# A change to a kernel

A Trainium2 kernel in raw Bass. Each change is traced through the code before it is run; then its result is given, and at the end why.

## The inputs

From the reference program:

~~~python
kernel_name = 'mk_decoder_postln_d1_seqx_r4_4de6a4'
~~~

The reference program's inputs, by name, type and shape:

~~~text
x: float32 [4, 512, 512]
itok_BxS_13_99985: int32 [4, 512]
ctx_2048: float32 [4, 512, 512]
L0_attn_Wq: float32 [512, 512]
L0_attn_Wk: float32 [512, 512]
L0_attn_Wv: float32 [512, 512]
L0_attn_Wo: float32 [512, 512]
L0_attn_Wg1: float32 [512, 32]
L0_attn_Wg2: float32 [32, 512]
L0_attn_norm_weight: float32 [512]
L0_ffn_gate_weight: float32 [128, 512]
L0_ffn_gate_up_proj: float32 [48, 384, 512]
L0_ffn_down_proj: float32 [48, 512, 192]
L0_ffn_old_to_new: int32 [128]
~~~

## The kernel

This version passes the check below. Parts that the changes do not touch are left out, as marked.

~~~python
from contextlib import ExitStack
import numpy as np
import concourse.bass as bass
from concourse import mybir
F32 = mybir.dt.float32
F32R = mybir.dt.float32r
BF16 = mybir.dt.bfloat16
F16 = mybir.dt.float16
I32 = mybir.dt.int32
U32 = mybir.dt.uint32
ALU = mybir.AluOpType
ACT = mybir.ActivationFunctionType
AX = mybir.AxisListType
P = 128
D = 512
KC = D // P
NB, SEQ = 4, 512
CH = SEQ // P
TOK = NB * SEQ
NT = TOK // P
H, HD = 16, 32
G = D // P
HG = P // HD
RANK = 32
LN_EPS, RMS_EPS = 1e-5, 1e-6
E1 = 4
VOCAB = 25000
PER = VOCAB // E1
SLOT_T = NT + E1 - 1
SLOTS = SLOT_T * P
W_PARTS = 7
OLD, E2, TOPK = 128, 48, 8
HALF_D = D // 2
FI = 192
CAP = 192
# ... lines 36 to 41 stand in the diff
ROW = D + E2
PIECES = [(j, j + 2) for j in range(0, NT - 2, 2)] + [(NT - 2, NT - 1), (NT - 1, NT)]
LAST = len(PIECES)
SPARE = 2 * P
ARENA = 75 * 256
HALVES = (slice(0, KC // 2), slice(KC // 2, KC))
NEG = -1e30
TAKEN = -3e38
ATTN_PACK = [("eye", P, (P,)), ("cos", P, (CH, HD)), ("sin", P, (CH, HD)), ("dk", P, (H,)), ("lam", P, (G,)), ("nw", P, (KC,)),
             ("dq", P, (G, P)), ("block", P, (P,)), ("wg1", P, (KC, RANK)), ("heads", P, (HD,))]
SORT_PACK = [("before", P, (P,)), ("ids", P, (NT,)), ("tile_no", P, (SLOT_T,)), ("n_iota", P, (E2,)),
             ("ab_iota", P, (NA + NBB,)), ("place_no", HALF, (2 * GE,)), ("diag8", GE * NA, (GE,)),
             ("row_ids", P, (NT,)), ("spread", GE * NA, (HALF,)), ("own_b", HALF, (NBB // 2,))]
def pack_rows(arrays, parts):
    out = np.zeros((P, sum(int(np.prod(shape)) for _, _, shape in parts)), np.float32)
    at = 0
    for name, rows, shape in parts:
        n = int(np.prod(shape))
# ... lines 60 to 97 left out
def build(nc, d):
    with ExitStack() as ctx:
        def sb(name, shape, dt=F32):
            return ctx.enter_context(nc.sbuf_tensor(name, shape, dt))
        def sem(name):
            return ctx.enter_context(nc.semaphore(name))
        def sem2(name):
            return [sem(name + "_even"), sem(name + "_odd")]
# ... lines 106 to 136 left out
        y2_d = nc.dram_tensor("y2_rows", (TOK + SPARE, D), F32, kind="Internal").ap()
# ... lines 138 to 140 left out
        before, ids, tile_no, n_iota, ab_iota, place_no, diag8, row_ids, spread, own_b = unpack("sort_pack", SORT_PACK)
        raw = sb("raw", [P, 4, KC, D])
# ... lines 143 to 261 left out
        raw_flat = raw[:, :, :, :].rearrange("p e k n -> p (e k n)")
        y2_all = raw_flat.rearrange("p (j n) -> p j n", n=D)
        with ExitStack() as until_c:
            w_hi = until_c.enter_context(nc.sbuf_tensor("w_hi", [P, 4, KC, D], F32R))
            w_lo = until_c.enter_context(nc.sbuf_tensor("w_lo", [P, 4, KC, D], F32R))
# ... lines 267 to 282 left out
        w_high = sem("w_high"); w_split = sem("w_split"); x_high = sem("x_high"); x_split = sem("x_split")
        o_high = sem("o_high")
        xT_in = sem2("xT_in")
        x_in = sem2("x_in")
# ... lines 287 to 298 left out
        add_made = sem("add_made"); add_cut = sem("add_cut"); st_decayed = sem("st_decayed"); st_new = sem("st_new")
        o_made = sem("o_made"); o_gated = sem("o_gated"); squared = sem("squared"); ms_made = sem("ms_made"); ms_copied = sem("ms_copied"); ms_turned = sem("ms_turned")
        ms_plus = sem("ms_plus"); rms_made = sem("rms_made"); o_normed = sem("o_normed")
        r_spread = sem("r_spread"); r_turned = sem("r_turned"); oT_copied = sem("oT_copied"); wo_made = sem("wo_made")
        r1_made = sem("r1_made"); stat_made = sem("stat_made"); mv_made = sem("mv_made")
        ve_made = sem("ve_made"); rstd_made = sem("rstd_made"); x1_made = sem("x1_made"); x1_kept = sem2("x1_kept")
        slot_token_in = sem("slot_token_in"); x1_got = sem2("x1_got")
        xg1_turned = sem("xg1_turned"); xg1_copied = sem("xg1_copied"); s_made = sem("s_made")
        s_silu = sem("s_silu"); h1_made = sem("h1_made"); h1_turned = sem("h1_turned"); h1_copied = sem("h1_copied")
        y1_made = sem("y1_made"); r2_made = sem("r2_made")
        x2_made = sem("x2_made")
        x2_turned = sem("x2_turned"); x2T_copied = sem("x2T_copied"); lg_made = sem("lg_made")
        router_v = sem("router_v"); rstep = sem("weights_v"); es_made = sem("es_made"); routed = sem("routed"); x2_kept = sem2("x2_kept")
        pick_v = sem("pick_v"); flagged = sem("flagged"); flags_kept = sem2("flags_kept")
        flags_in = sem("flags_in"); tab_v = sem("tab_v"); pos_made = sem("pos_made"); hot_made = sem("hot_made")
        tab_made = sem("tab_made"); tab_spread = sem("tab_spread"); place_made = sem("place_made")
        c_half = sem("c_half"); tstep = sem("place_v"); hot_parts = sem("hot_parts")
        tab_masked = sem("tab_masked"); tab_step = sem("tab_step"); passed = sem("passed")
        got = [sem("got_" + str(i)) for i in range(4)]; c_turned = sem2("c_turned"); c_copied = sem("c_copied"); w_copied = sem2("w_copied")
        gu_made = sem2("gu_made"); g_made = sem("g_made"); h_made = sem("h_made")
        dn_made = sem2("dn_made"); dn_split = sem2("dn_split"); dn_high = sem("dn_high"); h_high = sem("h_high"); h_split = sem("h_split"); y_scaled = sem2("y_scaled"); y_added = sem2("y_added"); y_seeded = sem2("y_seeded"); y_cleared = sem("y_cleared")
        r3_too = sem("r3_too"); r3_made = sem("r3_made"); y2_in = sem("y2_in")
        y_in = [sem("y_in_" + str(i)) for i in range(3)]; shift_made = sem("shift_made")
        out_made = sem("out_made"); out_kept = sem("out_kept")
        def tiles_of_a(eng, step, upto=CH):
            for c in range(2):
                step(0, c, c == 0, False)
            with eng.Fori(0, NB - 1) as i:
                for c in range(2, CH):
                    step(i, c, False, False)
                for c in range(2):
                    step(i + 1, c, False, False)
            for c in range(2, upto):
                step(NB - 1, c, False, c == CH - 1)
        def split_ahead(b, c):
            return not (isinstance(b, int) and b == NB - 1 and c >= 2)
        def next_of(b, c):
            return (b, c + 1) if c < CH - 1 else (b + 1, 0)
        def last_of(b, c):
            return (b, c - 1) if c else (b - 1, CH - 1)
        def at_least(eng, s, n):
            if not (isinstance(n, int) and n <= 0):
                eng.wait_ge(s, n)
# ... lines 342 to 345 left out
        def is_first(n):
            return isinstance(n, int) and n == 0
# ... lines 348 to 377 left out
        def _(sp):
            sp.dma_start(xT[:, 0], d["xT"][0]).then_inc(xT_in[0], 16)
            for i, half in enumerate(HALVES):
                sp.dma_start(raw[:, 2, half], d["wqkv"][:, 2, half]).then_inc(weights_in[i], 16)
            sp.dma_start(tok_i[:, :], d["tok"]).then_inc(sort_in, 16)
            sp.dma_start(whole(packs["sort_pack"]), d["sort_pack"]).then_inc(sort_in, 16)
            for n in range(2):
                for i, half in enumerate(HALVES):
                    sp.dma_start(raw[:, n, half], d["wqkv"][:, n, half]).then_inc(weights_in[2 * (n + 1) + i], 16)
# ... lines 387 to 392 left out
            sp.dma_start(raw[:, 3], d["wo"]).then_inc(wo_in, 16)
# ... lines 394 to 400 left out
            def spare_rows():
                for k in range(2):
# ... lines 403 to 407 left out
                    sp.dma_start(y2_d[r:r + P, :], zero[:, :]).then_inc(rows_cleared, 16)
# ... lines 409 to 412 left out
            def a_tile(b, c, first, last):
# ... lines 414 to 418 left out
                sp.dma_start(y2_d[bass.ds(P * t, P), :], zero[:, :]).then_inc(y_cleared, 16)
                if isinstance(t, int) and t == 1:
                    spare_rows()
                    sp.wait_ge(w_split, W_PARTS)
                    sp.dma_start(whole(raw), d["ctxw"]).then_inc(ctx_in, 16)
# ... lines 424 to 434 left out
                sp.dma_start(wdn_rest[slot], d["dn"][bass.ds(n, 1), P:FI, :].rearrange("a p h -> (a p) h")).then_inc(weights_in[slot], 16)
            sp.wait_ge(x1_got[0], 32)
            sp.wait_ge(w_split, W_PARTS + E1)
            for n in range(4):
                load_expert(n, n)
            sp.wait_ge(flags_kept[0], 16 * (SLOT_T - SLOT_T // 2))
            sp.wait_ge(flags_kept[1], 16 * (SLOT_T // 2))
            sp.dma_start(whole(flag_rows), flags_d[0:TOK, :].rearrange("(p j) n -> p j n", j=NT)).then_inc(flags_in, 16)
            sp.wait_ge(y1_made, SLOT_T)
            sp.wait_ge(s_made, 2 * SLOT_T)
            for n in range(4, RING):
                load_expert(n, n)
            with sp.Fori(0, E2 // RING - 1) as i:
                for m in range(RING):
                    sp.wait_ge(gu_made[m % 2], (RING // 2) * i + m // 2 + 1)
                    sp.wait_ge(dn_split[m % 2], (RING // 2) * i + m // 2 + 1)
                    load_expert(RING * i + m + RING, m)
            for p in range(2):
# ... lines 453 to 460 stand in the diff
            sp.wait_ge(place_made, NG + 2)
            for p in range(2):
                sp.wait_ge(y_added[p], 32 * (E2 // 2))
            for q in range(LAST):
                at_least(sp, y_in[q % 3], 16 * (q // 3))
                sp.dma_start(y_all[:, slice(*PIECES[q]), :], rows_of(y_d, q)).then_inc(y_in[q % 3], 16)
            for q in range(LAST):
                sp.wait_ge(out_made, q + 1)
                sp.dma_start(rows_of(d["out"], q), y_all[:, slice(*PIECES[q]), :]).then_inc(out_kept, 16)
            sp.wait_ge(out_kept, 16 * LAST)
        @block.tensor
        def _(pe):
            def three_passes(out, a_hi, a_lo, b_hi, b_lo, low=None, between=None):
                for i, (lhs, rhs) in enumerate(((a_hi, b_hi), (a_hi, b_lo), (a_lo, b_hi))):
                    if low and i == 2:
                        pe.wait_ge(*low)
                    for k in range(KC):
                        m = pe.matmul(out, lhs[:, k, :], rhs[:, k, :], start=(i == 0 and k == 0), stop=(i == 2 and k == KC - 1))
# ... lines 479 to 481 left out
            def project(n, made, read, times, b, c, between=None):
# ... lines 483 to 485 left out
                three_passes(ps[:, PX, :], x_hi, x_lo, w_hi[:, n], w_lo[:, n], between=between).then_inc(made, 1)
# ... lines 487 to 518 left out
            def project_o(b, c, now, cuts, between=None):
                t = 4 * b + c
                pe.wait_ge(o_high, t + 1)
                at_least(pe, w_split, W_PARTS)
# ... lines 523 to 525 left out
                three_passes(ps[:, PM, :], o_hi, o_lo, w_hi[:, 3], w_lo[:, 3], (oT_copied, t + 1), between).then_inc(wo_made, 1)
            def keep_warm(bank, times):
                for _ in range(times):
                    pe.matmul(ps[:, bank, 0:2 * P], ones[:, :], zero[:, 0:2 * P], start=True, stop=True)
# ... lines 530 to 617 left out
            def first_project(n, part, bank, made):
                for i, (lhs, rhs) in enumerate(((x_hi, w_hi[:, n]), (x_hi, w_lo[:, n]), (x_lo, w_hi[:, n]))):
                    for k in range(KC):
                        if i < 2 and k % 2 == 0:
                            pe.wait_ge((w_high, w_split)[i], part + k // 2 + 1)
# ... lines 623 to 647 left out
            keep_warm(PM, 4)
# ... lines 649 to 654 left out
            keep_warm(PM, 4)
# ... lines 656 to 659 left out
            keep_warm(PT, 4)
            project_o(b, c, t, 3 * NB)
            keep_warm(PT, 24)
            BT, BS, BH, BY, BX, BL = 0, 1, 3, 4, 6, (7, 5)
# ... lines 664 to 673 left out
            def up(j, p, k):
# ... lines 675 to 677 left out
                for half in range(2):
                    cols = slice(half * HALF_D, (half + 1) * HALF_D)
                    three_passes(ps[:, BS + half, 0:HALF_D], x_hi, x_lo, expert_part(w_hi, e)[:, :, cols], expert_part(w_lo, e)[:, :, cols],
                                 (xg1_copied, 2 * k + p + 1)).then_inc(s_made, 1)
            def turn_h(p, k, half):
                pe.wait_ge(h1_made, 2 * (2 * k + p) + half + 1)
                at_least(pe, h1_copied, 2 * k + p)
                for q in range(half * KC // 2, (half + 1) * KC // 2):
                    m = pe.transpose(ps[:, BH, q * P:(q + 1) * P], h1[:, q * P:(q + 1) * P], eye[:, :])
# ... lines 687 to 700 left out
            def b_tile(j, p, k, left, place):
# ... lines 702 to 708 left out
                if not is_first(j):
# ... lines 710 to 712 left out
                three_passes(ps[:, BY, :], o_hi, o_lo, expert_part(w_hi, e), expert_part(w_lo, e),
# ... lines 714 to 719 left out
            pe.wait_ge(w_split, W_PARTS + E1)
# ... lines 721 to 724 left out
            keep_warm(BH, 3)
            turn_x2((SLOT_T - 1) % 2, (SLOT_T - 1) // 2, (SLOT_T - 1) % 4)
            route((SLOT_T - 1) % 2, (SLOT_T - 1) // 2)
            keep_warm(BH, 15)
            def ahead_of(ns, bank, made):
                pe.wait_ge(tab_v, 2 * made)
                pe.matmul(ps[:, bank, ns], before_b[:, :], sel_so_far[:, ns, NT - 1], start=True, stop=True).then_inc(pos_made, 1)
            def table(done, n0=0, size=GE):
                pe.wait_ge(hot_made, done + 1)
                at_least(pe, tab_masked, done)
                for j in range(NT):
                    m = pe.matmul(ps[0:size * NA, 6, 0:size * NBB], hot_id[:, j, n0:n0 + size].rearrange("p n a -> p (n a)"),
                                  hot_b[:, j, n0:n0 + size].rearrange("p n b -> p (n b)"), start=(j == 0), stop=(j == NT - 1))
                m.then_inc(tab_made, 1)
            def spread_table(done, size=GE):
                pe.wait_ge(tab_masked, done + 1)
                at_least(pe, place_made, done)
                pe.matmul(ps[0:HALF, 7, 0:size * NBB], spread[0:size * NA, :], tab[0:size * NA, 0:size, :].rearrange("r n b -> r (n b)"),
                          start=True, stop=True).then_inc(tab_spread, 1)
            def between(g, m):
                if m == 6:
                    table(g + 3)
                if m == 7:
                    spread_table(g + 3)
# ... lines 749 to 761 stand in the diff
            CT, CG, CY = 0, 2, 4
            def c_turn(p, k, place, lap):
                pe.wait_ge(got[place], 32 * (lap + 1))
                at_least(pe, c_copied, 2 * (2 * k + p))
                for q in range(KC):
                    for h in range(2):
                        o = (q % 2) * CAP + h * HALF
                        m = pe.transpose(ps[:, CT + q // 2, o:o + HALF], xg[:, place, h, q * P:(q + 1) * P], eye[0:HALF, 0:HALF])
                m.then_inc(c_turned[p], 1)
            def c_up(p, k, slot, turn):
                pe.wait_ge(*weights_of(slot, turn))
                pe.wait_ge(c_copied, 2 * (2 * k + p + 1))
                at_least(pe, h_made, 2 * (2 * k + p))
                for part in range(3):
                    out = ps[:, CG, part * CAP:(part + 1) * CAP] if part < 2 else ps[:, CG + 1, 0:CAP]
                    for q in range(KC):
                        m = pe.matmul(out, wgu[slot][:, q, part * P:(part + 1) * P], xgT[:, p, q, :], start=(q == 0), stop=(q == KC - 1))
                m.then_inc(gu_made[p], 1)
# ... lines 780 to 791 left out
            def c_expert(n, p, k, left, slot, turn):
                first, last = is_first(n), left == 0
# ... lines 794 to 799 left out
            keep_warm(CG + 1, 2)
# ... lines 801 to 803 left out
        def _(act):
# ... lines 805 to 874 left out
            def high_wo():
                act.wait_ge(wo_in, 16)
                act.wait_ge(attn_in, 16)
                for k in range(KC):
                    m = act.activation(w_hi[:, 3, k, :], raw[:, 3, k, :], ACT.Copy, scale=nw[:, k:k + 1])
                m.then_inc(w_high, 1)
            def high_ctx(e):
                act.activation(w_hi[:, e], raw[:, e], ACT.Copy).then_inc(w_high, 1)
# ... lines 883 to 885 left out
            for at, n in enumerate((2, 0, 1)):
                for i, half in enumerate(HALVES):
                    act.wait_ge(weights_in[2 * at + i], 16)
                    act.activation(w_hi[:, n, half], raw[:, n, half], ACT.Copy).then_inc(w_high, 1)
# ... lines 890 to 913 left out
            BT, BS, BH, BX = 0, 1, 3, 6
# ... lines 915 to 930 left out
            def b_tile(j, p, k, left, place):
                act.wait_ge(h1_turned, 2 * k + p + 1)
                at_least(act, y1_made, 2 * k + p)
                act.activation(whole(o_hi).rearrange("p k t -> p (k t)"), ps[:, BH, :], ACT.Copy).then_inc(o_high, 1)
                if left:
                    high_x1(*after_it(p, k))
                if is_later(j):
                    exps(p, k - 1)
                if not is_first(j):
                    copy_x2(*before_it(p, k))
                if left:
                    front(*after_it(p, k))
            high_x1(0, 0)
            front(0, 0)
            slot_tiles(act, b_tile)
            exps((SLOT_T - 2) % 2, (SLOT_T - 2) // 2)
            copy_x2((SLOT_T - 1) % 2, (SLOT_T - 1) // 2)
            exps((SLOT_T - 1) % 2, (SLOT_T - 1) // 2)
            CT, CG, CY = 0, 2, 4
            def copy_x(p, k):
                act.wait_ge(c_turned[p], k + 1)
                act.activation(xgT[:, p, 0:2, :], ps[:, CT, 0:2 * CAP].rearrange("p (q s) -> p q s", q=2), ACT.Copy)\
                   .then_inc(c_copied, 1)
            def scale_y(p, k):
# ... lines 955 to 960 stand in the diff
                act.wait_ge(*weights_of(slot, turn))
                at_least(act, dn_made[p], k)
                act.activation(wdn_hi[p][:, 0, :], wdn[slot], ACT.Copy)
                act.activation(wdn_hi[p][0:P // 2, 1, :], wdn_rest[slot], ACT.Copy)
                act.activation(wdn_hi[p][P // 2:P, 1, :], wdn_rest[slot], ACT.Copy).then_inc(dn_high, 1)
                act.wait_ge(gu_made[p], k + 1)
                at_least(act, h_made, 2 * (2 * k + p))
                act.activation(g_a[:, :], ps[:, CG, 0:CAP], ACT.Silu).then_inc(g_made, 1)
                act.activation(g_c[P // 2:P, :], ps[0:P // 2, CG + 1, 0:CAP], ACT.Silu).then_inc(g_made, 1)
                if not last:
                    copy_x(1 - p, k + p)
                act.wait_ge(h_made, 2 * (2 * k + p + 1))
                act.activation(ha_hi[:, p, :], h_a[:, p, :], ACT.Copy)
                act.activation(hc[0:P // 2, p, :], h_c[P // 2:P, p, :], ACT.Copy)
                act.activation(hc_hi[P // 2:P, p, :], h_c[P // 2:P, p, :], ACT.Copy).then_inc(h_high, 1)
                if not first:
# ... lines 977 to 984 stand in the diff
            for q in range(LAST):
                act.wait_ge(shift_made, q + 1)
                for j in range(*PIECES[q]):
                    m = act.activation(y_all[:, j, :], y_all[:, j, :], ACT.Identity, bias=shift3[:, j:j + 1], scale=rstd3[:, j:j + 1])
                m.then_inc(out_made, 1)
        @block.vector
        def _(dve):
            dve.memset(ones[:, :], 1.0).then_inc(setup, 1)
            dve.memset(zero[:, :], 0.0).then_inc(zeroed, 1)
            def sort_tokens():
                dve.wait_ge(sort_in, 32)
                dve.tensor_copy(tok_f[:, :], tok_i[:, :]).then_inc(sort_v, 1)
                dve.wait_ge(sort_v, 1)
                for e in range(E1 - 1):
                    m = dve.tensor_scalar(ge[:, e, :], tok_f[:, :], float(PER * (e + 1)), None, ALU.is_ge)
                m.then_inc(sort_v, 1)
                dve.wait_ge(sort_v, 2)
                dve.tensor_scalar(onehot[:, 0, :], ge[:, 0, :], -1.0, 1.0, ALU.mult, ALU.add)
                dve.tensor_tensor(onehot[:, 1:E1 - 1, :], ge[:, 0:E1 - 2, :], ge[:, 1:E1 - 1, :], ALU.subtract)
                dve.tensor_copy(onehot[:, E1 - 1, :], ge[:, E1 - 2, :]).then_inc(sort_v, 1)
            def place_tokens():
# ... lines 1006 to 1019 left out
                dve.tensor_tensor(whole(rank), whole(rank), whole(total), ALU.subtract).then_inc(sort_v, 1)
# ... lines 1021 to 1023 left out
                dve.tensor_tensor(start[:, :], tiles_cum[:, :], tiles[:, :], ALU.subtract).then_inc(sort_v, 1)
# ... lines 1025 to 1086 left out
            def norm_o(b, c):
                t = 4 * b + c
                dve.wait_ge(r_turned, t + 1)
                at_least(dve, oT_copied, t)
                dve.tensor_tensor(whole(normed), ps[:, PX, :].rearrange("p (g t) -> p g t", g=G), whole(gated), ALU.mult).then_inc(o_normed, 1)
            def low_o(b, c):
# ... lines 1093 to 1095 left out
                dve.tensor_tensor(whole(o_lo), whole(normed), whole(o_hi).bitcast(F32), ALU.subtract).then_inc(oT_copied, 1)
# ... lines 1097 to 1108 left out
            def finish_x1(b, c):
# ... lines 1110 to 1112 left out
                dve.tensor_scalar(x1o[:, c % 2, :], r1[:, :], mv1[:, 0:1], rstd1[:, 0:1], ALU.subtract, ALU.mult).then_inc(x1_made, 1)
# ... lines 1114 to 1127 left out
            def a_tile(b, c, first, last):
# ... lines 1129 to 1139 left out
                if not first:
                    norm_o(*last_of(b, c))
# ... lines 1142 to 1158 left out
                for which in range(2):
                    turns(bn, cn, which)
                    rotated_sum(bn, cn, which)
                if split_ahead(b, c):
                    low_x(*next_of(bn, cn))
                gate_o(t)
                if not first:
                    layer_norm1(*last_of(b, c))
                if first:
                    low_wo()
                    pick_rows()
            def low_x(b, c):
                t = 4 * b + c
                dve.wait_ge(x_high, t + 1)
                dve.tensor_tensor(whole(x_lo), xT[:, c % 2], whole(x_hi).bitcast(F32), ALU.subtract).then_inc(x_split, 1)
            def low_wo():
                dve.wait_ge(w_high, W_PARTS)
                for k in range(KC):
# ... lines 1177 to 1187 stand in the diff
                    dve.wait_ge(w_high, 2 * i + h + 1)
                    dve.tensor_tensor(w_lo[:, n, half], raw[:, n, half], w_hi[:, n, half].bitcast(F32), ALU.subtract).then_inc(w_split, 1)
            sort_tokens()
            dve.wait_ge(attn_in, 16)
            turns(0, 0, 0)
            rotated_sum(0, 0, 0)
            low_x(0, 1)
            turns(0, 0, 1)
            rotated_sum(0, 0, 1)
            dve.wait_ge(late_in, 16 * (KC + 2))
            tiles_of_a(dve, a_tile, CH - 1)
            b, c, t = NB - 1, CH - 1, NT - 1
            decay_q(t)
            finish_x1(b, c - 2)
# ... lines 1202 to 1215 stand in the diff
            finish_x1(b, c)
            low_ctx(2)
            low_ctx(E1 - 1)
            BT, BS, BH, BY, BL = 0, 1, 3, 4, (7, 5)
            def hidden(p, k, half):
                n = 2 * (2 * k + p) + half
                cols = slice(half * HALF_D, (half + 1) * HALF_D)
                dve.wait_ge(s_silu, n + 1)
                at_least(dve, h1_turned, 2 * k + p)
                dve.tensor_tensor(h1[:, cols], ps[:, BS + half, 0:HALF_D], s_act[:, cols], ALU.mult).then_inc(h1_made, 1)
            def route(p, k):
                j = 2 * k + p
                v0 = 4 * j
                dve.wait_ge(lg_made, 2 * k + p + 1)
                dve.tensor_tensor(logits[:, :], ps[:, BL[p], 0:E2], kept_bias[:, :], ALU.add).then_inc(router_v, 1)
                dve.wait_ge(router_v, v0 + 1)
                settle(dve)
                dve.max(top8[:, :], logits[:, :]).then_inc(router_v, 1)
# ... lines 1234 to 1237 left out
            def low_h(p, k):
                dve.wait_ge(o_high, NT + 2 * k + p + 1)
                dve.tensor_tensor(whole(o_lo).rearrange("p k t -> p (k t)"), ps[:, BH, :],
                                  whole(o_hi).bitcast(F32).rearrange("p k t -> p (k t)"), ALU.subtract).then_inc(h1_copied, 1)
            def low_x1(p, k):
                dve.wait_ge(x_high, NT + 2 * k + p + 1)
                dve.tensor_tensor(whole(x_lo).rearrange("p k t -> p (k t)"), ps[:, BT, :],
                                  whole(x_hi).bitcast(F32).rearrange("p k t -> p (k t)"), ALU.subtract).then_inc(xg1_copied, 1)
# ... lines 1246 to 1267 left out
            def b_tile(j, p, k, left, place):
# ... lines 1269 to 1290 left out
                at_least(dve, y_seeded[p], 16 * (k - 1))
                dve.tensor_scalar(x2o[:, place, 0:D], r2[:, :], mv2[:, 0:1], rstd2[:, 0:1], ALU.subtract, ALU.mult).then_inc(x2_made, 1)
# ... lines 1293 to 1299 left out
            def mask_table(done, size=GE):
                dve.wait_ge(tab_made, done + 1)
                at_least(dve, tab_spread, done)
                dve.tensor_tensor(tab[0:size * NA, 0:size, :], ps[0:size * NA, 6, 0:size * NBB].rearrange("r (n b) -> r n b", n=size),
                                  diag8[0:size * NA, 0:size].unsqueeze(2).to_broadcast([size * NA, size, NBB]), ALU.mult).then_inc(tab_masked, 1)
            def cut_table(done, n0, size=GE):
                dve.wait_ge(tab_spread, done + 1)
                dve.tensor_tensor(own[:, 0:size, :].rearrange("r n (b h) -> r n b h", h=2),
                                  ps[0:HALF, 7, 0:size * NBB].rearrange("r (n b h) -> r n b h", n=size, h=2),
                                  own_b[:, :].unsqueeze(1).unsqueeze(3).to_broadcast([HALF, size, NBB // 2, 2]), ALU.mult).then_inc(tab_step, 1)
                dve.wait_ge(tab_step, 3 * done + 1)
                dve.tensor_reduce(at_place[:, 0:2 * size].rearrange("r (n h) -> r n h", h=2),
                                  own[:, 0:size, :].rearrange("r n (b h) -> r n h b", h=2), AX.X, ALU.add).then_inc(tab_step, 1)
                dve.wait_ge(tab_step, 3 * done + 2)
                dve.scalar_tensor_tensor(spare_place[:, 0:2 * size], at_place[:, 0:2 * size], 0.0, place_no[:, 0:2 * size],
                                         ALU.is_equal, ALU.mult).then_inc(tab_step, 1)
                dve.wait_ge(tab_step, 3 * done + 3)
                dve.scalar_tensor_tensor(place_token[:, bass.ds(2 * n0, 2 * size)], at_place[:, 0:2 * size], float(TOK), spare_place[:, 0:2 * size],
                                         ALU.add, ALU.add).then_inc(place_made, 1)
# ... lines 1319 to 1347 left out
            def one_hots_b(g, n0=0, size=GE, halves=(0, 1)):
                for half in halves:
                    js = slice(half * NT // 2, (half + 1) * NT // 2)
                    shape = [P, NT // 2, size, NBB]
                    dve.tensor_tensor(hot_b[:, js, n0:n0 + size, :], part_of(b_h, g, n0, size)[:, js].unsqueeze(3).to_broadcast(shape),
                                      ab_h[:, NA:NA + NBB].unsqueeze(1).unsqueeze(1).to_broadcast(shape), ALU.is_equal)
            def one_hots_a(g, n0=0, size=GE):
                shape = [P, NT, size, NA]
                dve.tensor_tensor(hot_a[:, :, n0:n0 + size, :], part_of(a_h, g, n0, size).unsqueeze(3).to_broadcast(shape),
                                  ab_h[:, 0:NA].unsqueeze(1).unsqueeze(1).to_broadcast(shape), ALU.is_equal).then_inc(hot_parts, 1)
            def hot_ids(done, n0=0, size=GE):
                dve.wait_ge(hot_parts, done + 1)
                dve.tensor_tensor(hot_id[:, :, n0:n0 + size, :].rearrange("p j n a -> p j (n a)"),
                                  hot_a[:, :, n0:n0 + size, :].rearrange("p j n a -> p j (n a)"),
                                  ids_h[:, :].unsqueeze(2).to_broadcast([P, NT, size * NA]), ALU.mult).then_inc(hot_made, 1)
            def between(g, m):
                if m == 0:
                    dve.wait_ge(tab_made, g + 3)
                    one_hots_b(g + 2, halves=(0,))
                if m == 1:
                    one_hots_b(g + 2, halves=(1,))
                if m == 2:
                    one_hots_a(g + 2)
                if m == 5:
                    hot_ids(g + 3)
                if m == 6:
                    mask_table(g + 3)
                if m == 7:
                    cut_table(g + 3, (g + 2) * GE)
            first, second = slice(0, GE), slice(GE, E2)
# ... lines 1378 to 1394 stand in the diff
            def copy_x(p, k):
                dve.wait_ge(c_turned[p], k + 1)
                dve.tensor_copy(xgT[:, p, 2:4, :], ps[:, CT + 1, 0:2 * CAP].rearrange("p (q s) -> p q s", q=2))\
                   .then_inc(c_copied, 1)
            def keep_w(n, p, k, place):
                dve.wait_ge(c_turned[p], k + 1)
                at_least(dve, y_scaled[p], 2 * k)
                dve.tensor_copy(w_col[:, p, :], xg[:, place, :, bass.ds(n + D, 1)].rearrange("p h a -> p (h a)")).then_inc(w_copied[p], 1)
            def scale_y(p, k):
# ... lines 1404 to 1409 stand in the diff
                dve.wait_ge(dn_high, 2 * k + p + 1)
                dve.tensor_tensor(wdn_lo[p][:, 0, :], wdn[slot], wdn_hi[p][:, 0, :].bitcast(F32), ALU.subtract)
                dve.tensor_tensor(wdn_lo[p][LO, 1, :], wdn_rest[slot], wdn_hi[p][rest_rows[slot], 1, :].bitcast(F32), ALU.subtract)\
                   .then_inc(dn_split[p], 1)
                dve.wait_ge(g_made, 2 * (2 * k + p) + 1)
                at_least(dve, dn_made[p], k)
                dve.tensor_tensor(h_a[:, p, :], ps[:, CG, CAP:2 * CAP], g_a[:, :], ALU.mult).then_inc(h_made, 1)
                dve.wait_ge(g_made, 2 * (2 * k + p) + 2)
                dve.tensor_tensor(h_c[HI, p, :], ps[HI, CG + 1, 0:CAP], g_c[HI, :], ALU.mult).then_inc(h_made, 1)
                if not last:
                    copy_x(1 - p, k + p)
                dve.wait_ge(h_high, 2 * k + p + 1)
                dve.tensor_tensor(ha_lo[:, p, :], h_a[:, p, :], ha_hi[:, p, :].bitcast(F32), ALU.subtract)
                dve.tensor_tensor(hc[HI, p, :], h_c[HI, p, :], hc_hi[HI, p, :].bitcast(F32), ALU.subtract).then_inc(h_split, 1)
                if not first:
# ... lines 1425 to 1432 stand in the diff
            one_hots_b(1)
            one_hots_a(1)
            experts(dve, c_expert, between)
            scale_y(1, E2 // 2 - 1)
            def shift_of(q):
                js = slice(*PIECES[q])
                dve.wait_ge(rstd_made, NT + SLOT_T + q + 1)
# ... lines 1440 to 1446 stand in the diff
                if hi - lo == 2:
                    dve.wait_ge(r3_too, q + 1)
                for j in range(lo, hi):
                    m = dve.bn_stats(stat3[:, j, :], y_all[:, j, :])
                m.then_inc(stat_made, 1)
                dve.wait_ge(stat_made, NT + SLOT_T + q + 1)
                for j in range(lo, hi):
                    m = dve.bn_aggr(mv3[:, j, :], stat3[:, j, :])
                m.then_inc(mv_made, 1)
                dve.wait_ge(mv_made, NT + SLOT_T + q + 1)
                settle(dve)
                dve.tensor_scalar(ve3[:, lo:hi], mv3[:, lo:hi, 1], LN_EPS, None, ALU.add).then_inc(ve_made, 1)
                if q:
                    shift_of(q - 1)
            shift_of(LAST - 1)
        @block.gpsimd
        def _(pool):
            pool.memset(minus_half[:, :], -0.5).then_inc(setup, 1)
# ... lines 1465 to 1530 left out
            def seed_y(j, p, k, place):
                at_least(pool, y_seeded[p], 16 * k)
                pool.wait_ge(x2_made, 2 * k + p + 1)
                settle(pool)
                pool.indirect_dma_start(out=y_d, out_offset=bass.IndirectOffsetOnAxis(ap=slot_token[:, j:j + 1].bitcast(U32), axis=0),
                                        in_=x2o[:, place, 0:D], in_offset=None).then_inc(y_seeded[p], 16)
# ... lines 1537 to 1542 left out
            def b_tile(j, p, k, left, place):
                if left == 2:
                    gather(j + 2, p, k + 1, (place + 2) % 4)
                pool.wait_ge(mv_made, NT + 2 * k + p + 1)
                settle(pool)
                pool.tensor_scalar(ve2[:, :], mv2[:, 1:2], 1.0, LN_EPS, ALU.mult, ALU.add).then_inc(ve_made, 1)
                pool.wait_ge(ve_made, NT + 2 * k + p + 1)
                pool.tensor_tensor(rstd2[:, :], ve2[:, :], minus_half[:, 0:1], ALU.pow).then_inc(rstd_made, 1)
                if is_later(j):
                    scatter_flags(j - 2, p, k - 1, (place - 2) % 4)
                    if left:
                        scatter_x2(j - 2, p, k - 1, (place - 2) % 4)
                        seed_y(j - 2, p, k - 1, (place - 2) % 4)
            pool.wait_ge(slot_token_in, 16)
            pool.wait_ge(rows_cleared, 4 * 16 * SPARE // P)
            pool.wait_ge(x1_kept[0], 16 * (NT // 2 + 1))
            pool.wait_ge(x1_kept[1], 16 * (NT // 2 + 1))
            gather(0, 0, 0, 0)
            gather(1, 1, 0, 1)
            for j in range(SLOT_T):
                b_tile(j, j % 2, j // 2, min(SLOT_T - 1 - j, 2), j % 4)
            def tile_of(j):
# ... lines 1565 to 1571 stand in the diff
            def c_gather(n):
                p, k, place = n % 2, n // 2, n % 4
                at_least(pool, w_copied[p], k - 1)
                at_least(pool, c_turned[p], k - 1)
                at_least(pool, got[place], 32 * (n // 4))
                settle(pool)
                for h in range(2):
                    pool.indirect_dma_start(out=xg[:, place, h, :], out_offset=None, in_=x2_d,
                                            in_offset=bass.IndirectOffsetOnAxis(ap=place_token[:, 2 * n + h:2 * n + h + 1].bitcast(U32), axis=0))\
                        .then_inc(got[place], 16)
            def c_scatter(n, p, k):
                at_least(pool, y_added[p], 32 * k)
                if n > DUAL:
                    pool.wait_ge(y_added[1 - p], 32 * (k + p))
                pool.wait_ge(y_scaled[p], 2 * (k + 1))
                settle(pool)
                for h in range(2):
                    pool.indirect_dma_start(out=y2_d if p and n < DUAL else y_d, out_offset=bass.IndirectOffsetOnAxis(ap=place_token[:, 2 * n + h:2 * n + h + 1].bitcast(U32), axis=0),
                                            in_=ye[:, p, h, :], in_offset=None, compute_op=ALU.add).then_inc(y_added[p], 16)
# ... lines 1591 to 1616 stand in the diff
            for q, (lo, hi) in enumerate(PIECES):
                if q + 1 < LAST and PIECES[q + 1][1] - PIECES[q + 1][0] == 2:
                    last_sum(q + 1)
                pool.wait_ge(ve_made, NT + SLOT_T + q + 1)
                settle(pool)
                pool.tensor_tensor(rstd3[:, lo:hi], ve3[:, lo:hi], minus_half[:, 0:hi - lo], ALU.pow).then_inc(rstd_made, 1)
def kernel(**inputs):
    import concourse.bacc as bacc
    from concourse.bass_utils import run_bass_kernel_spmd as run
    a = {k: np.asarray(v) for k, v in inputs.items()}
    x = a["x"].reshape(TOK, D)
    def rows(w):
        return w.reshape(KC, P, -1).transpose(1, 0, 2)
    gu = a["L0_ffn_gate_up_proj"]
    gu = np.concatenate([gu[:, 0:P], gu[:, FI:FI + P], gu[:, P:FI], gu[:, FI + P:]], 1)
    arrays = {
        "x": x,
        "xT": x.reshape(NT, P, KC, P).transpose(0, 3, 2, 1),
# ... lines 1635 to 1656 left out
~~~

## The check

Each version is built for the chip and then run in the instruction-level simulator with its race detector on. The run must end, and the outputs must be finite and agree with the reference within bounds. A version can fail by a data race, a semaphore race, a deadlock, NaN or inf, wrong values, a read of memory that it has not written, or a refusal by the build. The simulator fills memory that was never written with NaN and refuses most reads of bytes that still belong to an earlier tile.

## Change 1, to the kernel above

~~~diff
--- before.py
+++ after.py
@@ -36,6 +36,7 @@
 HALF = CAP // 2
 NA, NBB = 12, 16
 GE = 8
+FIRST = 2
 RING = 8
 DUAL = 42
 NG = E2 // GE
@@ -453,8 +454,9 @@
                 sp.wait_ge(gu_made[p], (E2 - 4) // 2)
                 sp.wait_ge(dn_split[p], (E2 - 4) // 2)
             sp.wait_ge(y_added[1], 32 * (DUAL // 2))
-            for q in range(4):
-                sp.dma_start(y2_all[:, 4 * q:4 * (q + 1), :], y2_d[4 * q * P:4 * (q + 1) * P, :].rearrange("(j p) n -> p j n", p=P)).then_inc(y2_in, 16)
+            for q in range(NT // 2):
+                at_least(sp, y2_in, 16 * (q - 1))
+                sp.dma_start(y2_all[:, 2 * q:2 * (q + 1), :], y2_d[2 * q * P:2 * (q + 1) * P, :].rearrange("(j p) n -> p j n", p=P)).then_inc(y2_in, 16)
             def rows_of(rows_d, q):
                 lo, hi = PIECES[q]
                 return rows_d[lo * P:hi * P, :].rearrange("(j p) n -> p j n", p=P)
@@ -749,13 +751,13 @@
             first, second = slice(0, GE), slice(GE, E2)
             pe.wait_ge(c_half, 2)
             ahead_of(first, 0, 1)
-            keep_warm(BH, 8)
-            table(0, 0, GE // 2)
-            spread_table(0, GE // 2)
+            keep_warm(BH, 6)
+            table(0, 0, FIRST)
+            spread_table(0, FIRST)
+            keep_warm(BH, 4)
+            table(1, FIRST, GE - FIRST)
             keep_warm(BH, 2)
-            table(1, GE // 2, GE // 2)
-            keep_warm(BH, 2)
-            spread_table(1, GE // 2)
+            spread_table(1, GE - FIRST)
             ahead_of(second, 1, 2)
             keep_warm(BH, 3)
             pe.wait_ge(tstep, 7)
@@ -955,6 +957,9 @@
                 act.wait_ge(dn_made[p], k + 1)
                 act.wait_ge(w_copied[p], k + 1)
                 at_least(act, y_added[p], 32 * k)
+                if is_first(k):
+                    act.wait_ge(y_seeded[0], 16 * (SLOT_T - SLOT_T // 2))
+                    act.wait_ge(y_seeded[1], 16 * (SLOT_T // 2))
                 act.activation(ye[:, p, 0, :], ps[0:HALF, CY, :], ACT.Copy, scale=w_col[:, p, 0:1]).then_inc(y_scaled[p], 1)
             def c_expert(n, p, k, left, slot, turn):
                 first, last = is_first(n), left == 0
@@ -977,8 +982,6 @@
                     scale_y(1 - p, k - (1 - p))
             for p in range(2):
                 act.activation(wdn_lo[p][P // 2:P, 1, :], zero[P // 2:P, :], ACT.Copy)
-            act.wait_ge(y_seeded[0], 16 * (SLOT_T - SLOT_T // 2))
-            act.wait_ge(y_seeded[1], 16 * (SLOT_T // 2))
             copy_x(0, 0)
             experts(act, c_expert)
             scale_y(1, E2 // 2 - 1)
@@ -1177,11 +1180,12 @@
                     m = dve.scalar_tensor_tensor(w_lo[:, 3, k, :], raw[:, 3, k, :], nw[:, k:k + 1], w_hi[:, 3, k, :].bitcast(F32),
                                                  ALU.mult, ALU.subtract)
                 m.then_inc(w_split, 1)
-            def low_part(n):
-                return dve.tensor_tensor(w_lo[:, n], raw[:, n], w_hi[:, n].bitcast(F32), ALU.subtract)
-            def low_ctx(e):
+            def low_ctx(e, halves=(0, 1)):
                 dve.wait_ge(w_high, W_PARTS + e + 1)
-                low_part(e).then_inc(w_split, 1)
+                for h in halves:
+                    m = dve.tensor_tensor(w_lo[:, e, HALVES[h]], raw[:, e, HALVES[h]], w_hi[:, e, HALVES[h]].bitcast(F32), ALU.subtract)
+                if h:
+                    m.then_inc(w_split, 1)
             low_x(0, 0)
             for i, n in enumerate((2, 0, 1)):
                 for h, half in enumerate(HALVES):
@@ -1202,14 +1206,15 @@
             plus_eps(b, c - 1)
             mask(t)
             norm_o(b, c - 1)
+            low_ctx(0, (0,))
             gate_o(t)
             low_o(b, c - 1)
+            low_ctx(0, (1,))
             plus_eps(b, c)
             dve.wait_ge(rms_made, t + 1)
+            norm_o(b, c)
             layer_norm1(b, c - 1)
-            norm_o(b, c)
             low_o(b, c)
-            low_ctx(0)
             low_ctx(1)
             finish_x1(b, c - 1)
             layer_norm1(b, c)
@@ -1378,17 +1383,18 @@
             dve.wait_ge(flags_in, 16)
             so_far(first, 0)
             places(first, 0, 0)
-            one_hots_b(0, 0, GE // 2)
-            one_hots_a(0, 0, GE // 2)
-            hot_ids(0, 0, GE // 2)
-            one_hots_b(0, GE // 2, GE // 2)
-            mask_table(0, GE // 2)
-            one_hots_a(0, GE // 2, GE // 2)
-            cut_table(0, 0, GE // 2)
-            hot_ids(1, GE // 2, GE // 2)
+            one_hots_b(0, 0, FIRST)
+            one_hots_a(0, 0, FIRST)
+            hot_ids(0, 0, FIRST)
+            one_hots_b(0, FIRST, GE - FIRST, (0,))
+            mask_table(0, FIRST)
+            cut_table(0, 0, FIRST)
+            one_hots_b(0, FIRST, GE - FIRST, (1,))
+            one_hots_a(0, FIRST, GE - FIRST)
+            hot_ids(1, FIRST, GE - FIRST)
             so_far(second, 2)
-            mask_table(1, GE // 2)
-            cut_table(1, GE // 2, GE // 2)
+            mask_table(1, GE - FIRST)
+            cut_table(1, FIRST, GE - FIRST)
             places(second, 1, 6)
             CT, CG, CY = 0, 2, 4
             LO, HI = slice(0, P // 2), slice(P // 2, P)
@@ -1404,6 +1410,9 @@
                 dve.wait_ge(dn_made[p], k + 1)
                 dve.wait_ge(w_copied[p], k + 1)
                 at_least(dve, y_added[p], 32 * k)
+                if is_first(k):
+                    dve.wait_ge(y_seeded[0], 16 * (SLOT_T - SLOT_T // 2))
+                    dve.wait_ge(y_seeded[1], 16 * (SLOT_T // 2))
                 dve.tensor_scalar(ye[:, p, 1, :], ps[0:HALF, CY + 1, :], w_col[:, p, 1:2], None, ALU.mult).then_inc(y_scaled[p], 1)
             def c_expert(n, p, k, left, slot, turn):
                 first, last = is_first(n), left == 0
@@ -1425,8 +1434,6 @@
                     scale_y(1 - p, k - (1 - p))
                 if not last:
                     keep_w(n + 1, 1 - p, k + p, (slot + 1) % 4)
-            dve.wait_ge(y_seeded[0], 16 * (SLOT_T - SLOT_T // 2))
-            dve.wait_ge(y_seeded[1], 16 * (SLOT_T // 2))
             copy_x(0, 0)
             keep_w(0, 0, 0, 0)
             dve.wait_ge(tab_made, 2)
@@ -1440,7 +1447,7 @@
                 dve.scalar_tensor_tensor(shift3[:, js], mv3[:, js, 0], -1.0, rstd3[:, js], ALU.mult, ALU.mult).then_inc(shift_made, 1)
             for q in range(LAST):
                 dve.wait_ge(y_in[q % 3], 16 * (q // 3 + 1))
-                dve.wait_ge(y2_in, 16 * 4)
+                dve.wait_ge(y2_in, 16 * (NT // 2))
                 lo, hi = PIECES[q]
                 dve.tensor_tensor(y_all[:, lo, :], y_all[:, lo, :], y2_all[:, lo, :], ALU.add).then_inc(r3_made, 1)
                 dve.wait_ge(r3_made, q + 1)
@@ -1565,7 +1572,6 @@
                 return j, j % 2, j // 2, j % 4
             scatter_flags(*tile_of(SLOT_T - 2))
             scatter_x2(*tile_of(SLOT_T - 3))
-            seed_y(*tile_of(SLOT_T - 3))
             scatter_flags(*tile_of(SLOT_T - 1))
             for j in (SLOT_T - 2, SLOT_T - 1):
                 scatter_x2(*tile_of(j))
@@ -1591,26 +1597,27 @@
             pool.wait_ge(x2_kept[0], 16 * (SLOT_T - SLOT_T // 2))
             pool.wait_ge(x2_kept[1], 16 * (SLOT_T // 2))
             pool.wait_ge(place_made, 1)
-            for n in range(3):
+            for n in range(FIRST):
                 c_gather(n)
-            for j in (SLOT_T - 2, SLOT_T - 1):
+            for j in (SLOT_T - 3, SLOT_T - 2, SLOT_T - 1):
                 seed_y(*tile_of(j))
-            pool.wait_ge(y_cleared, 16 * NT)
-            pool.wait_ge(y_seeded[0], 16 * (SLOT_T - SLOT_T // 2))
-            pool.wait_ge(y_seeded[1], 16 * (SLOT_T // 2))
+            pool.wait_ge(place_made, 2)
+            c_gather(2)
             for n in range(E2):
                 if n + 3 < E2:
-                    if n + 3 == GE // 2:
-                        pool.wait_ge(place_made, 2)
                     if (n + 3) % GE == 0:
                         pool.wait_ge(place_made, (n + 3) // GE + 2)
                     c_gather(n + 3)
+                if n == 1:
+                    pool.wait_ge(y_cleared, 16 * NT)
+                    pool.wait_ge(y_seeded[0], 16 * (SLOT_T - SLOT_T // 2))
+                    pool.wait_ge(y_seeded[1], 16 * (SLOT_T // 2))
                 if n:
                     c_scatter(n - 1, *before_it(n % 2, n // 2))
             c_scatter(E2 - 1, 1, E2 // 2 - 1)
             def last_sum(q):
                 pool.wait_ge(y_in[q % 3], 16 * (q // 3 + 1))
-                pool.wait_ge(y2_in, 16 * 4)
+                pool.wait_ge(y2_in, 16 * (NT // 2))
                 j = PIECES[q][0] + 1
                 pool.tensor_tensor(y_all[:, j, :], y_all[:, j, :], y2_all[:, j, :], ALU.add).then_inc(r3_too, 1)
             last_sum(0)
~~~

### Trace

1. The diff, hunk by hunk.
 - A constant `FIRST = 2` is added.
 - SP replaces four `y2_d` loads with eight two-tile loads on the one semaphore `y2_in`, with a wait `at_least(sp, y2_in, 16 * (q - 1))` before each.
 - PE splits the first table 2+6 instead of 4+4 (banks 6 and 7, `tab_made`, `tab_spread`) and moves the warm-up matmuls in bank 3.
 - ACT and DVE move their `y_seeded` waits into `scale_y` under `is_first(k)`.
 - DVE cuts `low_ctx` into halves, moves context 0 earlier, and swaps `norm_o(b, c)` with `layer_norm1(b, c - 1)`.
 - DVE reorders its one-hots, masks and cuts for 2+6.
 - The `y2_in` waits on DVE and Pool become `16 * (NT // 2)`.
 - Pool moves `seed_y` of tile 16, gathers experts 0 and 1 first, then seeds, then gathers 2, and takes the `y_cleared` and `y_seeded` waits at n = 1.

2. `y2_all` loads, extent. NT = 16, so q runs 0 to 7 and the slices are 0:2 up to 14:16, rows 0 to 2047 of `y2_d`. `y2_all` is `raw` as 4*4*512 = 8192 floats, which is 16 rows of 512. All sixteen tiles are covered once. The final count is 8 * 16 = 128, matching `16 * (NT // 2)` on DVE and Pool, so a full sum is awaited before any read.

3. `y2_in`, intermediate waits. At q = 0 the value is -16 and at q = 1 it is 0; `at_least` drops both. Loads 0 and 1 are issued together, each adding 16 to `y2_in`. At q = 2 SP runs `wait_ge(y2_in, 16)`. Which load meets it? The two can contribute up to 32, in sixteen parts each. The Trainium skill's DMA page says that a HWDGE DMA's engines post separately, that completion is not FIFO per issuing engine, and that two DMAs in flight on one semaphore can fill each other's counts. So 16 may be load 0 alone, load 1 alone, or parts of both.

4. The same wait later. At q = 3 the wait is 32 with loads 0, 1 and 2 issued (48 possible), since passing 16 did not establish that a particular load ended. At q = 7 it is 96 with seven loads issued (112 possible). Every one of these six waits is below the issued total, so none pins a load. Could an order elsewhere close it? All eight loads are issued on SP, and queue position does not order completion. There is no other semaphore on them.

5. Comparison within the printed code. `y_in` uses three semaphores with `at_least(sp, y_in[q % 3], 16 * (q // 3))` before each issue, so at most one DMA is in flight per semaphore. `got[place]` adds two DMAs and is waited at the full 32. `y_seeded[p]` waits `16 * k` before the next seed. `out_kept`, `y_cleared` and the old `y2_in` are awaited only at totals. The new SP wait is the only printed one below the issued count. It guards no data, since the destinations are disjoint, yet it is a wait that different increments can meet.

6. Table split, first part. `table(0, 0, 2)` writes `ps[0:24, 6, 0:32]`. `mask_table(0, 2)` waits `tab_made` 1; `spread_table(0, 2)` waits `tab_masked` 1; `cut_table(0, 0, 2)` waits `tab_spread` 1 and writes `place_token` columns 0:4. Between them DVE does only the first half of `one_hots_b`, columns 2:8, disjoint from the 0:2 that PE reads. No cycle appears: PE needs only `hot_made` 1 and `tab_masked` 1 up to there.

7. Table split, second part. `one_hots_a` makes `hot_parts` 2, and `hot_ids(1, 2, 6)` makes `hot_made` 2. `table(1, 2, 6)` fills `ps[0:72, 6, 0:96]`. `spread_table(1)` waits `tab_masked` 2 and `place_made` 1; the latter comes from `cut_table(0)`, which precedes it on DVE. `so_far(second, 2)` precedes `mask_table(1)`, and PE's `ahead_of(second, 1, 2)` follows `spread_table(1)`, as before. `cut_table(1, 2, 6)` writes columns 4:16. The counts agree.

8. Gathers. `place_made` 1 covers experts 0 and 1, exactly `range(FIRST)`. `place_made` 2 covers 2 to 7; n + 3 = 8 waits for 8 // 8 + 2 = 3. No gather reads an unwritten `place_token` column.

9. Seeds. SLOT_T = 19. Tile 16 (p = 0, k = 8) is seeded before tile 18 (p = 0, k = 9, which waits 144), so the order is satisfiable. Loop trips j = 16 and 17 seed tiles 14 and 15. DVE's tile 18 waits 128, which tile 14 completes, so it does not need tile 16's later seed. Place 0 of `x2o`, holding tile 16, is not reused by tiles 17 or 18.

10. Moved `y_seeded` waits. Removed before `copy_x(0, 0)`, they guarded whatever follows. `scale_y(0, 0)` on both engines now waits for all seeds before writing `ye`. If `scale_y(1, 0)` receives a non-integer k, the earlier pass on the same engine has already waited. Pool waits at n = 1 before the first `c_scatter(0, ...)`, so `y_d` is seeded before the accumulate. `c_gather(3)` and `c_gather(4)` now precede that wait; whether `xg` shares bytes with `x2o` stands in left-out allocation lines.

11. `low_ctx`. `(0,)` leaves h = 0 and no increment; `(1,)` and the default end at h = 1 and increment once, so `w_split` still reaches W_PARTS + 4. The halves cover `w_lo[:, 0]`. The wait for `w_high` 8 now precedes `gate_o(t)` and `norm_o(b, c)`. ACT's place for `high_ctx(0)` lies in left-out lines, so a cycle there cannot be shown or excluded. ACT's write of `w_hi[:, 0]` needs the same projection finished as the write of `w_lo[:, 0]`, so that pairing is at least consistent.

12. `norm_o` swap. `norm_o(b, c)` waits `r_turned` 16 and `oT_copied` 15; `low_o(b, c - 1)` has gone before it on DVE. `normed` is therefore free.

13. Weighing. Steps 3 to 5 give a fault that holds on every schedule: from q = 2 SP waits for a count that two unordered loads on one semaphore can supply. The left-out ACT order and `xg` placement are only possibilities. The expected first failure is a semaphore race on `y2_in`; a pass would need the detector to treat same-queue loads as ordered.

Verdict before the run: it fails with a semaphore race (chance of passing: 27 in 100).

### Result

The version failed with a semaphore race.

~~~text
SemaphoreRace: SP (I-420) waits for semaphore $247 y2_in >= 16, which can be met by SP (I-417) (incremented it to 16) and also by SP (I-418) (incremented it to 32): on hardware the wait may pass after either.
~~~

## Trying a fix

Step 3 found it: the message's wait for `y2_in` >= 16 is SP's at q = 2, and the increments to 16 and 32 belong to loads 0 and 1. A repair must await only issued totals; waiting before each pair does so without another semaphore.

~~~diff
--- before.py
+++ after.py
@@ -456,5 +456,6 @@
             sp.wait_ge(y_added[1], 32 * (DUAL // 2))
             for q in range(NT // 2):
-                at_least(sp, y2_in, 16 * (q - 1))
+                if q % 2 == 0:
+                    at_least(sp, y2_in, 16 * q)
                 sp.dma_start(y2_all[:, 2 * q:2 * (q + 1), :], y2_d[2 * q * P:2 * (q + 1) * P, :].rearrange("(j p) n -> p j n", p=P)).then_inc(y2_in, 16)
             def rows_of(rows_d, q):
~~~

SP now waits for 32, 64 and 96 at q = 2, 4 and 6, each the sum of all increments issued so far, so no other load can meet a wait. At most two loads stay in flight, and the final 128 on DVE and Pool is unchanged. No semaphore or memory is added. The remaining risk is a second fault hidden by this one, likely around the moved `y_seeded` waits or early `low_ctx`, whose partners are partly left out. Chance of passing: 77 in 100.

The patched version passed the check.

The run confirms that waiting for both loads of a pair clears the message; the patched version was not run on a chip. The patch cures the fault and keeps eight loads, but gives up overlap between pairs: load 2 now needs loads 0 and 1 both in. "must await only issued totals" is too strong: DVE's `y_in[q % 3]` wait can be for 16 with 32 issued, safely.

## Why change 1 failed

A wait is ambiguous when an increment that it does not count can meet it in place of one that it counts, being ordered neither after the wait nor after the increments that it counts. The message names loads 0 and 1 as such a pair, which agrees with the Trainium skill's DMA page. Before the change the four `y2_in` loads had no wait between them; only the total of 64 was awaited. By the code only the checker objects: the slices are disjoint and every reader awaits all 128, so an early pass merely puts more loads in flight.

The trace in hindsight. Steps 3 and 4 decided it, with the correct loads and bounds. Step 5 is false in "the only printed one below the issued count": `dve.wait_ge(y_in[q % 3], 16 * (q // 3 + 1))` can wait for 16 with 32 issued, since SP issues load q + 3 once load q is in; that one is safe because SP first awaited the full 16. Step 6 is false in "PE needs only `hot_made` 1 and `tab_masked` 1": PE also waits `c_half` 2 and `tab_v` 2 there. Steps 10 and 11 left the placement of `xg` and ACT's `high_ctx` order open on left-out lines; the patched version keeps both changes, so under this check neither fails.

To carry over. When a change throttles DMAs with a wait on the semaphore they share, compare each wait's value with the total already issued on it: if more can be issued than awaited, and an increment beyond the awaited count is ordered neither after the wait nor after the increments that it counts, different DMAs can meet the wait.
